# A change to a kernel

A Trainium2 kernel in raw Bass. Each change is traced through the code before it is run; then its result is given, and at the end why.

## The inputs

From the reference program:

~~~python
kernel_name = 'mk_prb_d1_jaxref_r4_78d7f6'
_drawn_inputs = setup_inputs
def setup_inputs(seed: int=0):
    np.random.seed(seed)
    _w = jnp.asarray
    def _L0_attn_setup():
        import jax, jax.numpy as jnp
        import numpy as np
        D_MODEL = 256
        D_STATE = 16
        D_CONV = 4
        EXPAND = 2
        D_INNER = D_MODEL * EXPAND
        B_SZ = 2
        SEQ = 1024
        key = jax.random.key(seed)
        ks = jax.random.split(key, 11)
        rn = lambda i, shape, scale=1.0: jax.random.normal(ks[i], shape, jnp.float32) * scale
        return {'x': rn(0, (B_SZ, SEQ, D_MODEL)), 'W_in': rn(1, (D_MODEL, D_INNER), D_MODEL ** (-0.5)), 'b_in': rn(2, (D_INNER,), 0.01), 'conv_w': rn(3, (D_INNER, 1, D_CONV), 0.1), 'conv_b': rn(4, (D_INNER,), 0.01), 'A': rn(5, (D_STATE, D_STATE), 0.1), 'Bp': rn(6, (D_STATE,)), 'Cp': rn(7, (D_STATE,)), 'Dp': rn(8, (1,)), 'W_out': rn(9, (D_INNER, D_MODEL), D_INNER ** (-0.5)), 'b_out': rn(10, (D_MODEL,), 0.01)}
    _L0_attn_in = _L0_attn_setup()
    def _L0_ffn_setup():
        import jax, jax.numpy as jnp
        import numpy as np
        NUM_HEADS = 16
        TOP_K = 2
        key = jax.random.key(seed)
        ks = jax.random.split(key, 5)
        B, S, D, E = (4, 512, 256, 8)
        scale = 0.02
        return {'x': jax.random.normal(ks[0], (B, S, D), dtype=jnp.float32), 'W_qkv': jax.random.normal(ks[1], (D, 3 * D), dtype=jnp.float32) * scale, 'b_qkv': jnp.zeros((3 * D,), dtype=jnp.float32), 'W_gate': jax.random.normal(ks[2], (D, E), dtype=jnp.float32) * scale, 'b_gate': jnp.zeros((E,), dtype=jnp.float32), 'W_experts': jax.random.normal(ks[3], (E, D, D), dtype=jnp.float32) * scale, 'b_experts': jnp.zeros((E, D), dtype=jnp.float32)}
    _L0_ffn_in = _L0_ffn_setup()
    _d = {'L0_attn_x': _L0_attn_in['x'], 'L0_attn_W_in': _L0_attn_in['W_in'], 'L0_attn_b_in': _L0_attn_in['b_in'], 'L0_attn_conv_w': _L0_attn_in['conv_w'], 'L0_attn_conv_b': _L0_attn_in['conv_b'], 'L0_attn_A': _L0_attn_in['A'], 'L0_attn_Bp': _L0_attn_in['Bp'], 'L0_attn_Cp': _L0_attn_in['Cp'], 'L0_attn_Dp': _L0_attn_in['Dp'], 'L0_attn_W_out': _L0_attn_in['W_out'], 'L0_attn_b_out': _L0_attn_in['b_out'], 'L0_ffn_W_qkv': _L0_ffn_in['W_qkv'], 'L0_ffn_b_qkv': _L0_ffn_in['b_qkv'], 'L0_ffn_W_gate': _L0_ffn_in['W_gate'], 'L0_ffn_b_gate': _L0_ffn_in['b_gate'], 'L0_ffn_W_experts': _L0_ffn_in['W_experts'], 'L0_ffn_b_experts': _L0_ffn_in['b_experts']}
    _x0 = _d['L0_attn_x']
    _d['L0_attn_x'] = jax.random.normal(jax.random.fold_in(jax.random.key(seed), 1), (8, 512, 256), dtype=_x0.dtype)
    del _x0
    return _d
def setup_inputs(seed=0):
    import zlib
    import numpy as np
    out = dict(_drawn_inputs(seed))
    spreads = {'L0_ffn_b_qkv': (0.0, 0.1),
     'L0_ffn_b_gate': (0.0, 0.273),
     'L0_ffn_b_experts': (0.0, 0.361)}
    factors = {'L0_attn_b_in': 8.0, 'L0_attn_b_out': 6.082, 'L0_ffn_W_qkv': 4.433}
    for name, (base, spread) in spreads.items():
        noise = np.random.default_rng([zlib.crc32(name.encode()), seed]).standard_normal(out[name].shape)
        drawn = base * np.exp(spread * noise) if base else spread * noise
        out[name] = jnp.asarray(drawn.astype(out[name].dtype))
    for name, factor in factors.items():
        out[name] = (out[name] * factor).astype(out[name].dtype)
    return out
~~~

## The kernel

This version passes the check below. Parts that the changes do not touch are left out, as marked.

~~~python
from collections import namedtuple
from contextlib import ExitStack
import concourse.bass as bass
from concourse import mybir
F32 = mybir.dt.float32
F32R = mybir.dt.float32r
ALU = mybir.AluOpType
ACT = mybir.ActivationFunctionType
AX = mybir.AxisListType
NB = 8
NG = 4 * NB
# ... lines 12 to 17 stand in the diff
W_E = (W_E0, W_E1, W_E2, W_E3)
Unit = namedtuple("Unit", "kind b i t read bank use frees item before")
COST = {"T": 0.45, "V": 0.75, "Q": 1.42, "Z": 2.05, "Y": 1.42, "C": 0.45, "M": 1.42, "O": 1.5, "B": 0.25, "D": 1.42,
        "X": 0.15, "P": 0.45}
VECTOR = {"T": {1: 0.7}, "V": {1: 0.2}, "Q": {1: 0.8}, "Z": {1: 1.4}, "P": {1: 0.7}, "X": {1: 0.3},
          "Y": {2: 1.1, 3: 1.1, 4: 1.1, 5: 1.1, 6: 0.85}}
WANTED = {("T", i): -30 for i in range(2)}
WANTED.update({("V", i): -30 for i in range(4)})
WANTED.update({("Z", i): -20 for i in range(2)})
WANTED.update({("Q", i): -30 for i in range(4)})
WANTED.update({("Y", i): 4 * i - 8 for i in range(4)})
# ... lines 29 to 39 stand in the diff
    todo = [(k, b, i) for b in range(NB) for k, i in WANTED if b == 0 or k != "B"]
    todo = sorted((u for u in todo if u not in at), key=lambda u: 32 * u[1] + WANTED[u[0], u[2]])
    vector = [1.25 * (0 <= t < STEPS) for t in range(END + 40)]
    def load(kind, b, i, t):
        for k, us in VECTOR.get(kind, {}).items():
            vector[t + k] += us
        if (kind, i) == ("V", 3):
            for k in (3, 4, 5, 6):
                vector[t + k] += 0.6
    def after(key, k):
# ... lines 50 to 56 stand in the diff
            return max(after(("T", b, 1), 1), 32 * b - 10 if i < 2 else 32 * b + 6 if b else 7)
        if kind == "B":
            return 5
        if kind == "Z":
            return max(xh[b] + 5, 4) if b in xh else END
        if kind == "Y":
            t = after(("Z", b, 1), 1) if i == 0 else after(("Y", b, i - 1), 4)
            return max(t, after(("B", 0, 3), 1)) if b == 0 else t
        if kind in "CM":
            return after(("V", b, 3), 8 if kind == "M" else 9)
        return max(after(("Y", b, i // 2 * 2 + 1), 9), after(("C", b, 0), 1))
# ... lines 68 to 74 stand in the diff
        spent = min(spent, 0.0) + max(left / max(last - t, 1), vector[t]) - fixed(t) - sum(COST[u[0]] for u in row)
        for u in row:
            load(*u, t)
        g, rest = divmod(t - 8, 8)
        if rest == 0 and 0 <= g < NG:
            row.append(("X", g // 4, g))
            load(*row[-1], t)
            spent -= COST["X"]
        g, rest = divmod(t - LAG - 9, 8)
        if rest == 0 and 0 <= g < NG:
            row.append(("P", g // 4, g))
            load(*row[-1], t)
            spent -= COST["P"]
        while spent > 0:
# ... lines 89 to 92 left out
            for u in [u, ("Z", u[1], 1)] if u[0] == "Z" else [u]:
                row.append(u)
                at[u] = t
                spent -= COST[u[0]]
# ... lines 97 to 100 left out
            if u[0] == "Y" and u[2] == 3:
                xh[u[1] + 1] = max(ln[u[1] + 1] + 5, t + 1)
                ln[u[1] + 2] = max(32 * u[1] + 64 - 29, xh[u[1] + 1] + 1)
                for k, us in ((0, 1.2), (1, 1.2), (3, 0.85), (4, 0.85)):
                    vector[ln[u[1] + 2] + k] += us
    assert not todo, todo
    for b in range(NB):
        assert max(at["Q", b, 0], at["Q", b, 1]) < 32 * b - 5 + 7 * (b == 0)
        assert max(at["Q", b, 2], at["Q", b, 3]) < 32 * b + 11
        assert b == 0 or at["C", b - 1, 0] < at["V", b, 3] + 6
        assert b < 2 or at["M", b - 2, 15] < at["V", b, 3] + 6
        assert b == 0 or xh[b - 1] + 4 < ln[b] + 5 and at["T", b - 1, 1] < ln[b] + 3
    units, n, item, uses, frees, held = {}, 0, 0, [0] * 3, [0] * 3, [None] * 3
    used, free = [-9] * 3, [-9] * 3
    for t, row in steps.items():
        units[t] = []
        for k, (kind, b, i) in enumerate(row):
# ... lines 118 to 123 left out
            if kind == "Z":
                free[bank] = END if i == 0 else t
                if i == 1:
                    free[units[t][-1].bank] = t
            item += 2 * (kind in "MO")
            held[bank] = u
            units[t].append(u)
# ... lines 131 to 137 stand in the diff
        ("c", "POOL", 5), ("h0", "POOL", 5), ("h1", "POOL", 5), ("l", "DVE", 6)]
ON = {name: on for name, on, _ in GATE}
def gate_at(t, engine):
    for b in range(NB):
        for name, on, late in GATE:
            if on == engine and UNIT["V", b, 3].t + 1 + late == t:
# ... lines 144 to 148 left out
def store_at(b):
    return max(UNIT["P", b, 4 * b + 3].read + 1, UNIT["M", b, 15].read + 2, UNIT["O", b, 3].read + 2)
# ... lines 151 to 155 left out
def program(nc, x, wqk, bqk, wqk0, bqk0, wvg, bv, bg, win, bin_, cw, cwt, cb, A, AT_, Bp, Cp, Dp, wout, bout, wexp, bexp, out):
    ctx = ExitStack()
    with ctx:
        def sb(name, shape, dt=F32):
            return ctx.enter_context(nc.sbuf_tensor(name, shape, dt))
        def sem(name):
            return ctx.enter_context(nc.semaphore(name))
        def F(ap):
            return ap.bitcast(F32)
        PS = [ctx.enter_context(nc.psum_tensor(f"PS{i}", [128, 512], F32)) for i in range(4)]
        OB, FB = PS[0], PS[1:4]
        SB = ctx.enter_context(nc.psum_tensor("SB", [128, 2, 512], F32))
        TB = ctx.enter_context(nc.psum_tensor("TB", [128, 2, 512], F32))
        qst = sb("qst", [128, 3, 2, 512], F32R)
        kst = sb("kst", [128, 3, 2, 512], F32R)
        Pt = sb("Pt", [128, NP, 2, 512])
        uc = sb("uc", [128, 2, 512])
        with ExitStack() as start:
            raw2 = start.enter_context(nc.sbuf_tensor("raw2", [128, 2, 512], F32))
            raw3 = start.enter_context(nc.sbuf_tensor("raw3", [128, 2, 512], F32))
            tiny = start.enter_context(nc.sbuf_tensor("tiny", [128, 4, 512], F32))
            kprow = start.enter_context(nc.sbuf_tensor("kprow", [128, 768], F32))
            halves = start.enter_context(nc.sbuf_tensor("halves", [128, 2, 256], F32R))
            sst = start.enter_context(nc.sbuf_tensor("sst", [128, 512], F32R))
# ... lines 180 to 193 left out
        wouth = sb("wouth", [128, 4, 256], F32R)
        woutl = sb("woutl", [128, 4, 256], F32R)
        weh = sb("weh", [128, 2, 2048], F32R)
        wel = sb("wel", [128, 2, 2048], F32R)
        Rh = sb("Rh", [128, 640], F32R)
        Rl = sb("Rl", [128, 640], F32R)
        Bt = sb("Bt", [128, 4, 512])
        V = sb("V", [128, 2, 4, 16, 17])
        acc = sb("acc", [128, 3, 4, 256])
        xn = sb("xn", [128, 4, 256])
        xh = sb("xh", [128, 1024], F32R)
# ... lines 205 to 224 left out
        at = sb("at", [128, 256])
# ... lines 226 to 233 left out
        sraw = tiny[0:68, 0, :]
        bwr = tiny[0:68, 1, :]
        cbr = tiny[0:68, 2, :]
        binr = tiny[0:68, 3, :]
        bst = halves[0:68, :, :].rearrange("p a c -> p (a c)")
# ... lines 239 to 246 left out
        Rraw = ys[:, :, :].rearrange("p a c -> p (a c)")[:, 0:640]
# ... lines 248 to 253 left out
        s_c = [sem(f"const_in{i}") for i in range(12)]
# ... lines 255 to 259 left out
        s_bt, s_srs = sem("bias_rows_in"), sem("step_rows_in")
# ... lines 261 to 267 left out
        s_ex, s_mh, s_ot = sem("exp_done"), sem("max_hi"), sem("ot_copied")
        s_xTh, s_V, s_qkh, s_zh = sem("xT_hi"), sem("V_copied"), sem("qk_hi"), sem("z_hi")
        s_th, s_yh, s_xh, s_mc = sem("tanh_done"), sem("y_hi"), sem("x_hi"), sem("mt_filled")
        s_pm0, s_Rh, s_bh = sem("decay_done"), sem("R_hi"), sem("b_hi")
        s_dh, s_sh, s_wh = sem("first_stack_hi"), sem("step_rows_hi"), sem("bias_products_hi")
        s_lo = [sem(f"w_lo{i}") for i in range(9)]
        s_init = sem("vector_init")
        s_mx = sem("max_done")
        s_bn, s_ag, s_ve, s_xn = sem("bn_done"), sem("aggr_done"), sem("var_done"), sem("xn_done")
        s_cv, s_y, s_rc = sem("conv_taps"), sem("y_done"), sem("recip_done")
        s_kv, s_kp, s_Rl = sem("krylov_copied"), sem("kernel_row"), sem("R_lo")
        s_bw, s_bl = sem("bias_products"), sem("b_lo")
        s_kz, s_dl, s_sl = sem("krylov_zeroed"), sem("first_stack_lo"), sem("bias_stacks_lo")
# ... lines 281 to 287 left out
        stages = [
            (mt[:, :, :].rearrange("p a c -> p (a c)").rearrange("p (k n) -> p k n", k=2), wqk, wqkh[:, :, :], wqkl[:, :, :], 1.0),
            (Pt[:, 1, :, :].rearrange("p a c -> p (a c)")[:, 0:528].rearrange("p (k n) -> p k n", k=2), wvg,
             wvh[:, :, :], wvl[:, :, :], 1.0),
# ... lines 292 to 298 stand in the diff
        ]
        small = [
            (am[:, 0, :], A), (am[:, 1, :], AT_), (V0[0:16, 0:1], Bp.rearrange("(p o) -> p o", o=1)),
# ... lines 302 to 306 left out
        C_A, C_AT, C_BP, C_CP, C_DP, C_BQ, C_BG, C_CW, C_D0, C_CR, C_CC, C_BQ0 = range(12)
        def full(kind, b, i):
            u = UNIT[kind, b, i]
            return s_full[u.bank], u.use
        def freed(kind, b, i):
            u = UNIT[kind, b, i]
# ... lines 313 to 323 left out
        def half_stack(e, g, h, s):
# ... lines 325 to 328 left out
            else:
                e.wait_ge(s_pad, 2 * g + 2)
                e.wait_ge(*full("D", 0, 3))
            src = slice(p, p + 32)
            for w, stack, low in ((0, qst, 2), (1, kst, 1)):
                e.wait_ge(s_qkh, 4 * b + 2 * half + w + 1)
                for k in [n for n in range(3) if n != low] + [low]:
# ... lines 336 to 338 left out
                    e.dma_start(F(stack[dst, r, :, :]), F((qkl if k == low else qkh)[src, w, :])).then_inc(s, 16)
        def shifted_rows(e, k, s):
            p = (0, 64, 8, 72, 16, 80, 24, 88)[k]
            src = kp[p:p + 1, :]
            e.dma_start(Rraw[16 * k:16 * k + 16, :],
                        bass.AP(src.tensor, src.offset + 128 - 16 * k, [[src.ap[0][0], 1], [-1, 16], [1, 640]])).then_inc(s, 16)
        def step_rows(e, p, s):
# ... lines 346 to 351 stand in the diff
            def three(P, pairs, start=True, stop=True):
                n, k, ins = 3 * len(pairs), 0, None
                for (lh, ll), (rh, rl) in pairs:
# ... lines 355 to 358 left out
            def unit(u):
# ... lines 360 to 362 left out
                if u.kind == "X":
                    e.wait_ge(s_mx, 8 * i + 8)
# ... lines 365 to 371 left out
                elif u.kind == "T":
# ... lines 373 to 378 left out
                elif u.kind == "V":
                    if i == 0:
                        e.wait_ge(*freed("T", b, 1))
                        if b == 0:
                            e.wait_ge(s_lo[W_VG], 1)
# ... lines 384 to 386 left out
                elif u.kind == "Q":
                    half, w = divmod(i, 2)
                    if i == 0:
                        e.wait_ge(*freed("T", b, 1))
                        if b == 0:
                            e.wait_ge(s_lo[W_QK], 1)
# ... lines 393 to 395 left out
                elif u.kind == "D":
                    if i == 0:
                        e.wait_ge(*freed("T", 0, 1))
                        e.wait_ge(s_lo[W_Q0], 1)
# ... lines 400 to 402 left out
                elif u.kind == "Z":
                    if i == 0:
                        e.wait_ge(s_xl, 4 * b + 4)
                        if b == 0:
                            e.wait_ge(s_Rl, 1)
# ... lines 408 to 413 left out
                elif u.kind == "Y":
                    if i == 0:
                        e.wait_ge(*freed("Z", b, 1))
                        if b == 0:
                            e.wait_ge(s_lo[W_IN], 1)
# ... lines 419 to 425 left out
                elif u.kind == "M":
                    a, e2 = i % 4, i // 4
                    if b == 0 and a == 0:
                        e.wait_ge(s_lo[W_E[e2]], 1)
# ... lines 430 to 432 left out
                elif u.kind == "O":
                    half, a2 = divmod(i, 2)
                    if a2 == 0:
                        e.wait_ge(s_yl, 4 * b + 2 * half + 2)
                        if half == 0:
                            e.wait_ge(*freed("C", b, 0))
                            if b == 0:
                                e.wait_ge(s_be, 48)
                                e.wait_ge(s_lo[W_OUT], 4)
                    for a in (2 * a2, 2 * a2 + 1):
# ... lines 443 to 446 left out
                        ins = three(o, [((yh[:, 2 * half + k, ts], yl[:, 2 * half + k, ts]),
                                         (wouth[:, 2 * half + k, :], woutl[:, 2 * half + k, :])) for k in range(2)],
                                    start=(half == 1))
                elif u.kind == "B":
                    if i == 0:
                        e.wait_ge(s_sl, 2)
                    ins = e.matmul(P[:, :], bst[:, 128 * i:128 * i + 128], sst[0:68, :], start=True, stop=True)
                ins.then_inc(s_full[u.bank], 1)
            def krylov(s):
                P = TB[:, s % 2, :]
                m = 1 << s
                pw, pt = Pm[:, s % 2, 0:17], Pm[:, s % 2, 17:34]
                if s == 0:
                    e.wait_ge(s_pm0, 2)
                    for c in (C_BP, C_D0, C_CR, C_CC):
                        e.wait_ge(s_c[c], 16)
                else:
                    e.wait_ge(s_kv, 2 * s)
                ins = e.matmul(P[0:17, 0:m], pt, V0[:, 0:m], start=True, stop=True)
                if s < 8:
                    e.matmul(P[0:17, 256:273], pt, pw, start=True, stop=True)
                    ins = e.matmul(P[0:17, 273:290], pw, pt, start=True, stop=True)
                ins.then_inc(s_kx, 1)
            def score(t):
                g, a, jj = t // 8, t % 8 // 2, t % 2
                if t:
                    e.wait_ge(s_mx, t)
                if t in (0, 1):
                    e.wait_ge(*freed("D", 0, 2 * t + 1))
                elif t % 8 == 0:
                    e.wait_ge(*stacked(g))
                for h in range(2):
                    rows = slice(64 * h, 64 * h + 48)
                    ins = e.matmul(SB[:, h, :], qst[rows, g % 3, jj, 128 * a:128 * a + 128], kst[rows, g % 3, jj, :],
                                   start=True, stop=True)
# ... lines 482 to 489 stand in the diff
                if t % 8 == 0:
# ... lines 491 to 497 stand in the diff
                g, a = m // 4, m % 4
                e.wait_ge(s_ex, 2 * m + 2)
                if a == 0:
# ... lines 501 to 507 left out
                for j in range(4):
                    ins = e.matmul(OB[32 * j:32 * j + 17, :], V[:, g // 4 % 2, a, 4 * (g % 4) + j, :],
                                   Pt[:, (2 * m + j % 2) % NP, j // 2, :], start=(a == 0), stop=(a == 3))
                ins.then_inc(s_PV, 1)
            def idle_turns(n):
                for _ in range(n):
# ... lines 514 to 520 stand in the diff
            for t in range(-1, END):
                if 0 <= t < STEPS:
                    score(t)
                if LAG <= t < STEPS + LAG:
                    turned(t - LAG)
                m, odd = divmod(t - LAG - 2, 2)
                if odd == 0 and 0 <= m < STEPS // 2:
                    values(m)
                for u in AT[t]:
                    unit(u)
                    if t == -1:
# ... lines 532 to 537 stand in the diff
                        e.matmul(TB[:, 1, :], ct, V0[:, :], start=True, stop=True).then_inc(s_kr, 1)
                if 0 <= t < 8 and not AT[t]:
                    idle_turns(4)
        @block.scalar
        def _(e):
            def split(w):
                stg, src, hi, lo, sc = stages[w]
                e.wait_ge(s_w[w], 16)
                e.activation(hi, stg, ACT.Copy, scale=sc).then_inc(s_hi[w], 1)
            def mt_copy(item, P, scale=None):
                if item >= NM:
                    e.wait_ge(s_mt, item - NM + 1)
                elif item == 0:
                    e.wait_ge(s_lo[W_QK], 1)
                if scale is None:
                    return e.copy(mt[:, item % NM, :], P)
                return e.activation(mt[:, item % NM, :], P, ACT.Copy, scale=scale)
            def unit(u):
# ... lines 556 to 559 left out
                if u.kind == "X":
                    if i:
                        e.wait_ge(*max_rows(i - 1))
                    e.copy(mh[:, :], P[0:16, 0:128]).then_inc(s_mh, 1)
                elif u.kind == "T":
                    if b == 1 and i == 0:
                        e.wait_ge(s_lo[W_E2], 1)
                        e.wait_ge(s_lo[W_E3], 1)
                    e.copy(xTh[b % 2][:, i, :], P[:, :]).then_inc(s_xTh, 1)
                elif u.kind == "V":
                    if b >= 2 and i == 0:
                        e.wait_ge(s_PV, 16 * (b - 1))
                    e.copy(V[:, b % 2, i, :, 0:16], P[:, 0:256].rearrange("p (h d) -> p h d", h=16)).then_inc(s_V, 1)
                elif u.kind == "Q":
                    half, w = divmod(i, 2)
                    g = 4 * b + 2 * half
                    if w == 0:
                        if g:
                            e.wait_ge(*stacked(g - 1))
                        else:
                            e.wait_ge(s_c[C_BQ], 16)
                    m = 2 * w + half
                    e.activation(qkh[:, w, :], P[:, :], ACT.Identity, bias=bq[:, m:m + 1]).then_inc(s_qkh, 1)
                elif u.kind == "D":
                    jj, w = divmod(i, 2)
                    if i == 0:
                        e.wait_ge(s_c[C_BQ0], 16)
                    if w == 0:
                        e.activation(qst[:, 0, jj, :], P[:, :], ACT.Identity, bias=bq0[:, jj:jj + 1]).then_inc(s_dh, 2)
                    else:
                        e.wait_ge(s_pad, 2)
                        for h in range(2):
                            r = slice(64 * h, 64 * h + 48)
                            e.activation(kst[r, 0, jj, :], P[r, :], ACT.Identity,
                                         bias=bq0[r, 2 + jj:3 + jj]).then_inc(s_dh, 1)
                elif u.kind == "Z":
                    e.wait_ge(*full("Z", b, 0))
                    for f in range(2):
                        e.copy(zh[:, f, :], FB[UNIT["Z", b, f].bank][:, :]).then_inc(s_zh, 1)
                elif u.kind == "Y":
# ... lines 600 to 607 stand in the diff
                        e.wait_ge(*full("O", b - 1, 1))
                    e.copy(cT[:, :], P[0:72, :]).then_inc(s_free[u.bank], 1)
                elif u.kind == "M":
# ... lines 611 to 619 left out
                elif u.kind == "B":
                    if i == 0:
                        e.wait_ge(s_lo[W_E0], 1)
                        e.wait_ge(s_lo[W_E1], 1)
                    e.copy(Bt[:, i, :], P[:, :]).then_inc(s_free[u.bank], 1)
            def tanh(b, d):
# ... lines 626 to 631 left out
                e.activation(th[:, :], ys[:, d % 2, :], ACT.Tanh, scale=0.5).then_inc(s_th, 1)
            def y_hi(b, d):
# ... lines 634 to 638 left out
                e.copy(yh[:, d, :], th[:, :]).then_inc(s_yh, 1)
            def x_hi(b, a):
# ... lines 641 to 643 left out
                e.copy(xhn[:, a, :], xn[:, a, :]).then_inc(s_xh, 1)
            def krylov(s):
                P = TB[:, s % 2, :]
                m = 1 << s
                e.wait_ge(s_kx, s + 1)
                if s < 8:
                    e.copy(Pm[:, (s + 1) % 2, :], P[0:17, 256:290]).then_inc(s_kv, 1)
                e.copy(V0[:, m:2 * m], P[0:17, 0:m]).then_inc(s_kv, 1)
            def at_start(t):
# ... lines 653 to 683 stand in the diff
            e.wait_ge(s_c[C_AT], 16)
            for k in range(2):
                e.activation(Pm[0:16, 0, 17 * k:17 * k + 16], am[:, k, :], ACT.Tanh).then_inc(s_pm0, 1)
            for s in range(2):
                krylov(s)
            split(W_Q0)
# ... lines 690 to 697 stand in the diff
                    if T >= NP:
# ... lines 699 to 705 stand in the diff
                    if g:
                        e.wait_ge(*full("P", (g - 1) // 4, g - 1))
                    else:
                        e.wait_ge(s_kr, 1)
                    e.copy(ot[:, :], OB[:, :]).then_inc(s_ot, 1)
                for u in late(t):
                    unit(u)
                    if t == -1:
                        for s in KRYLOV.get((u.kind, u.i), ()):
                            krylov(s)
# ... lines 716 to 721 stand in the diff
                        e.copy(kp[:, 256:768], TB[:, 1, :]).then_inc(s_kp, 1)
                        e.wait_ge(s_kp, 1)
                        e.wait_ge(s_c[C_DP], 16)
# ... lines 725 to 734 left out
                for b, name in gate_at(t, "ACT"):
                    e.wait_ge(*gate_done(b, "s"))
                    e.activation(G[:, 1, :, :], G[:, 0, :, :], ACT.Exp).then_inc(s_gate["ACT"], 1)
                at_start(t)
        @block.vector
        def _(e):
            def split(w):
                stg, src, hi, lo, sc = stages[w]
                e.wait_ge(s_hi[w], 1)
                if w == W_OUT:
                    for a in range(4):
                        e.scalar_tensor_tensor(out=lo[:, a, :], in0=stg[:, a, :], scalar=sc, in1=F(hi)[:, a, :],
                                               op0=ALU.mult, op1=ALU.subtract).then_inc(s_lo[w], 1)
                else:
                    e.tensor_tensor(lo, stg, F(hi), ALU.subtract).then_inc(s_lo[w], 1)
            def conv(b, d, s):
                y, v, n = ys[:, d % 2, :], uc[:, d % 2, :], 4 * b + d
                if s == 0:
# ... lines 753 to 755 left out
                    else:
                        e.wait_ge(s_Rl, 1)
                        if n == 0:
                            e.wait_ge(s_c[C_CW], 16)
# ... lines 760 to 768 left out
            def unit(u):
                P, b, i = FB[u.bank], u.b, u.i
                if u.kind == "X":
                    e.wait_ge(s_mh, i + 1)
                    ins = e.tensor_tensor(ml[:, :], P[0:16, 0:128], F(mh[:, :]), ALU.subtract)
                elif u.kind == "P":
                    return normalise(i)
                elif u.kind == "T":
                    e.wait_ge(s_xTh, 2 * b + i + 1)
                    ins = e.tensor_tensor(xTl[b % 2][:, i, :], P[:, :], F(xTh[b % 2][:, i, :]), ALU.subtract)
                elif u.kind == "V":
                    e.wait_ge(s_V, 4 * b + i + 1)
                    if i == 0:
                        if b:
                            e.wait_ge(*gate_done(b - 1, "c"))
                        else:
                            e.wait_ge(s_c[C_BG], 16)
                    ins = e.tensor_tensor(G[:, 0, i, :], P[:, 256:264], bgb[:, :], ALU.add)
                elif u.kind == "Q":
                    half, w = divmod(i, 2)
                    m = 2 * w + half
                    e.wait_ge(s_qkh, 4 * b + i + 1)
                    ins = e.scalar_tensor_tensor(out=qkl[:, w, :], in0=P[:, :], scalar=bq[:, m:m + 1],
                                                 in1=F(qkh[:, w, :]), op0=ALU.add, op1=ALU.subtract)
                elif u.kind == "Z" and i == 1:
                    for f in range(2):
                        v = UNIT["Z", b, f]
                        e.wait_ge(s_zh, 2 * b + f + 1)
                        e.tensor_tensor(zl[:, f, :], FB[v.bank][:, :], F(zh[:, f, :]),
                                        ALU.subtract).then_inc(s_free[v.bank], 1)
                    return
                elif u.kind == "D":
                    jj, w = divmod(i, 2)
                    stack = (qst, kst)[w]
                    for h in range(2):
                        r = slice(64 * h + 32 - 32 * w, 64 * h + 48 - 32 * w)
                        e.wait_ge(s_dh, 2 * i + 2 if w == 0 else 2 * i + h + 1)
                        ins = e.scalar_tensor_tensor(out=stack[r, 0, jj, :], in0=P[r, :],
                                                     scalar=bq0[r, 2 * w + jj:2 * w + jj + 1],
                                                     in1=F(stack[r, 0, jj, :]), op0=ALU.add, op1=ALU.subtract)
                        if h == 0:
                            ins.then_inc(s_dl, 1)
                else:
                    return
                ins.then_inc(s_free[u.bank], 1)
            def normalise(g):
# ... lines 815 to 823 left out
                e.tensor_tensor(at[:, :].rearrange("p (a c) -> p a c", c=16), O4[:, :, 0:16],
                                rc[:, :].unsqueeze(2).to_broadcast([128, 16, 16]),
                                ALU.mult).then_inc(s_free[u.bank], 1)
            def gate(b, name):
                def bc(v):
                    return v.unsqueeze(2).to_broadcast([128, 4, 8])
                def after(*names):
                    for k in names:
                        e.wait_ge(*gate_done(b, k))
                src = 2 if name in ("x0", "q0") else 0
                if name == "m":
                    for a in range(4):
                        e.wait_ge(*freed("V", b, a))
# ... lines 837 to 846 left out
                elif name[0] == "q":
                    after("x" + name[1])
                    ins = e.tensor_tensor(G[:, 3, :, :], G[:, src, :, :], bc(g4[:, 3, :]), ALU.is_ge)
                elif name[0] == "y":
                    after("w" + name[1])
                    ins = e.tensor_reduce(g4[:, 4, :], G[:, 3, :, :], AX.X, ALU.max)
                elif name[0] == "k":
                    after("y" + name[1])
                    ins = e.tensor_tensor(G[:, 4 + int(name[1]), :, :], G[:, 3, :, :], bc(g4[:, 4, :]), ALU.is_equal)
                elif name == "d":
                    after("k0")
                    ins = e.scalar_tensor_tensor(out=G[:, 0, :, :], in0=G[:, 4, :, :], scalar=-2.0, in1=G[:, 2, :, :],
                                                 op0=ALU.mult, op1=ALU.add)
                else:
                    after("h0", "h1")
                    if b == 0:
                        e.wait_ge(s_init, 4)
                    ins = e.tensor_tensor(cst[:, :, 20:28], cpad[:, b % 2, :, :], F(cst[:, :, 0:8]), ALU.subtract)
                ins.then_inc(s_gate["DVE"], 1)
            def layer_norm(b, k):
                if 0 <= k < 4:
# ... lines 868 to 872 left out
                    e.bn_stats(st6[:, k, :], acc[:, b % 3, k, :]).then_inc(s_bn, 1)
                    e.wait_ge(s_bn, 4 * b + k + 1)
                    e.bn_aggr(mv[:, k, :], st6[:, k, :]).then_inc(s_ag, 1)
                if k == 3:
                    e.wait_ge(s_ag, 4 * b + 4)
                    e.tensor_scalar(ve[:, :], mv[:, :, 1], 1e-5, None, ALU.add).then_inc(s_ve, 1)
                if 5 <= k < 9:
                    a = k - 5
                    if a == 0:
                        e.wait_ge(s_rs, b + 1)
                        if b:
                            e.wait_ge(s_xl, 4 * b)
                            e.wait_ge(*full("T", b - 1, 1))
# ... lines 886 to 912 stand in the diff
                e.wait_ge(s_S, t + 1)
                if t % 8 == 0 and g >= 2:
                    e.wait_ge(*full("X", (g - 2) // 4, g - 2))
                e.tensor_reduce(mx[:, g % 2, 0:2, 4 * jj + a], SB[:, :, :], AX.X, ALU.max).then_inc(s_mx, 1)
            e.memset(Pm[:, 0, :], 0.0).then_inc(s_kz, 1)
            e.memset(V0[:, 0:1], 0.0).then_inc(s_kz, 1)
            e.wait_ge(s_kz, 1)
            for c in (16, 33):
                e.memset(Pm[:, 0, c:c + 1], 1.0).then_inc(s_kz, 1)
            e.wait_ge(s_kz, 3)
            e.memset(Pm[0:16, 0, 16:17], 0.0).then_inc(s_kz, 1)
            e.memset(OB[:, :], 0.0).then_inc(s_init, 1)
            e.memset(F(cst[:, :, :]), 0.0).then_inc(s_init, 1)
            e.memset(F(be[:, :]), 0.0).then_inc(s_init, 1)
            e.wait_ge(s_init, 2)
            e.memset(F(cst[:, :, 0:28]), 1.0).then_inc(s_init, 1)
            e.memset(mx[:, :, :, :], 0.0).then_inc(s_init, 1)
            for k in range(9):
# ... lines 931 to 943 stand in the diff
                        split(W_VG)
                for b, d in y_read(t - 5):
                    e.wait_ge(s_th, 4 * b + d + 1)
                    e.scalar_tensor_tensor(out=th[:, :], in0=th[:, :], scalar=1.0, in1=ys[:, d % 2, :], op0=ALU.add,
                                           op1=ALU.mult).then_inc(s_y, 1)
# ... lines 949 to 959 left out
        def _(e):
            last = {}
            def acc_settled(b, a):
                if (b, a) in last:
                    e.wait_ge(*last[b, a])
                else:
                    e.wait_ge(s_xn, 4 * b + a + 1)
            def grow(item, b, a):
                e.wait_ge(s_mc, item + 1)
                acc_settled(b, a)
                v = acc[:, b % 3, a, :]
                e.tensor_tensor(v, v, mt[:, item % NM, :], ALU.add).then_inc(s_mt, 1)
                last[b, a] = s_mt, item + 1
            def add_attention(g):
                b, c = g // 4, 64 * (g % 4)
                v = acc[:, b % 3, :, c:c + 64]
# ... lines 976 to 978 left out
                e.tensor_tensor(v, v, at[:, :].rearrange("p (a c) -> p a c", a=4), ALU.add).then_inc(s_ad, 1)
                for a in range(4):
                    last[b, a] = s_ad, g + 1
            def gate(b, name):
# ... lines 983 to 1000 left out
                elif name == "c":
                    e.wait_ge(*gate_done(b, "t"))
                    if b >= 2:
                        e.wait_ge(s_mc, UNIT["M", b - 2, 15].item + 2)
# ... lines 1005 to 1013 left out
            def split(w):
                stg, src, hi, lo, sc = stages[w]
                e.wait_ge(s_hi[w], 1)
                e.tensor_tensor(lo, stg, F(hi), ALU.subtract).then_inc(s_lo[w], 1)
            def unit(u):
                if u.kind in "MO":
                    for k in range(2):
                        grow(u.item + k, u.b, u.i % 4 if u.kind == "M" else 2 * (u.i % 2) + k)
                elif u.kind == "P":
                    add_attention(u.i)
# ... lines 1024 to 1032 left out
            for h in range(2):
                e.memset(F(kst[64 * h + 32:64 * h + 64, 0, :, :]), -1.0).then_inc(s_pad, 1)
# ... lines 1035 to 1042 left out
            e.wait_ge(s_c[C_CP], 16)
            e.tensor_copy(ct[0:16, :], cpc[:, 0:1].to_broadcast([16, 128])).then_inc(s_ct, 1)
            e.wait_ge(s_xn, 4)
            for r in (1, 2):
                for h in range(2):
                    e.memset(F(kst[64 * h + 32:64 * h + 64, r, :, :]), -1.0).then_inc(s_pad, 1)
                    e.wait_ge(s_pad, 2 * r + h + 1)
            for k in range(8):
# ... lines 1051 to 1056 stand in the diff
            for t in range(-1, END + 1):
                for b in range(NB):
                    a = t - XH[b] - 1
                    if 0 <= a < 4:
                        e.wait_ge(s_xh, 4 * b + a + 1)
                        e.tensor_tensor(xln[:, a, :], xn[:, a, :], F(xhn[:, a, :]), ALU.subtract).then_inc(s_xl, 1)
                for u in early(t) + late(t):
                    unit(u)
                for b, name in gate_at(t, "POOL"):
                    gate(b, name)
                for b in range(1, NB):
                    if t == LN[b] + 2:
# ... lines 1069 to 1076 stand in the diff
                        e.wait_ge(*full("B", 0, 3))
                        e.wait_ge(s_be, 48)
                    e.tensor_tensor(yl[:, d, :], th[:, :], F(yh[:, d, :]), ALU.subtract).then_inc(s_yl, 1)
        @block.sync
        def _(e):
            def load_const(c):
                e.dma_start(*small[c]).then_inc(s_c[c], 16)
            def load_w(w):
                e.dma_start(stages[w][0], kp_rows(stages[w][1])).then_inc(s_w[w], 16)
            def load_x(b):
                e.dma_start(acc[:, b % 3, :, :], x[b].rearrange("(a p) d -> p a d", p=128)).then_inc(s_x[b % 3], 16)
# ... lines 1088 to 1090 left out
            def max_row(g):
                e.wait_ge(*freed("X", g // 4, g))
                for h in range(2):
                    for k, m in enumerate((mh, ml)):
                        row = slice(64 * h + 48 + k, 64 * h + 49 + k)
                        e.dma_start(F(qst[row, g % 3, :, :]), F(m[8 * h:8 * h + 8, :])).then_inc(s_mr[g % 3], 16)
            def store(b):
                e.wait_ge(s_ad, 4 * b + 4)
                e.wait_ge(s_mt, max(UNIT["O", b, 3].item, UNIT["M", b, 15].item) + 2)
                e.dma_start(out[b].rearrange("(a p) d -> p a d", p=128), acc[:, b % 3, :, :]).then_inc(s_out, 16)
            for a in range(4):
                e.dma_start(acc[:, 0, a, :], x[0, 128 * a:128 * a + 128, :]).then_inc(s_x0[a], 16)
# ... lines 1103 to 1105 left out
            load_w(W_E0)
            load_w(W_E1)
            e.wait_ge(s_tz, 1)
            for p in (0, 32, 64):
                e.dma_start(bwr[p:p + 4, :], cwt).then_inc(s_bt, 16)
                e.dma_start(cbr[p + 3:p + 4, :], cb).then_inc(s_bt, 16)
                e.dma_start(binr[p:p + 4, :], bin_).then_inc(s_bt, 16)
            for part, src in ((slice(96, 104), bexp), (slice(104, 105), bout), (slice(105, 106), bv)):
                e.dma_start(tiny[part, 2, 0:256], src).then_inc(s_br, 16)
            load_x(1)
            for w in (W_IN, W_E2, W_OUT, W_E3):
                load_w(w)
            e.wait_ge(s_kp, 3)
            for k in range(4):
                shifted_rows(e, k, s_rr[0])
# ... lines 1121 to 1131 stand in the diff
                    for part, src in ((slice(0, 10), bhi), (slice(10, 20), blo), (slice(20, 28), bhi[0:8, :])):
                        e.dma_start(F(be[part, :]), F(src)).then_inc(s_be, 16)
                g, rest = divmod(t - 8, 8)
                if rest == 0 and 0 <= g < NG:
                    max_row(g)
                for b in range(NB):
                    if t == store_at(b):
                        store(b)
                        if b + 3 < NB:
                            e.wait_ge(s_out, 16 * b + 16)
                            load_x(b + 3)
            e.wait_ge(s_out, 16 * NB)
def kernel(**inputs):
# ... lines 1145 to 1153 left out
    lay = {
        "x": t["L0_attn_x"],
        "wqk": heads(wqkv[:, 0:512]),
        "bqk": heads(bqkv[0:512]).reshape(4, 128).T,
# ... lines 1158 to 1167 left out
        "cwt": t["L0_attn_conv_w"].T,
# ... lines 1169 to 1189 left out
~~~

## The check

Each version is built for the chip and then run in the instruction-level simulator with its race detector on. The run must end, and the outputs must be finite and agree with the reference within bounds. A version can fail by a data race, a semaphore race, a deadlock, NaN or inf, wrong values, a read of memory that it has not written, or a refusal by the build. The simulator fills memory that was never written with NaN and refuses most reads of bytes that still belong to an earlier tile. The race detector takes semaphore waits and drains, with what follows from them, as order. Queue order serves between TensorE's matmuls and transposes, except in the row-tile case below; on another engine it does not order a compute instruction's write after an earlier compute instruction's read, whatever the distance. It also counts as data races, when nothing orders them, two engines on one PSUM bank and 32-partition quadrant, reads included; two matmuls from different row tiles of one tiling mode into one bank and quadrant; and two Pool instructions in which different Q7 cores both read or both write the same 16 partitions, the cores being counted from each operand's start partition. A wait on an engine's compute instruction covers its earlier compute instructions. Most reads of SBUF or PSUM bytes last written under another tensor's name are refused, padding included.

## Change 1, to the kernel above

~~~diff
--- before.py
+++ after.py
@@ -12,6 +12,7 @@
 STEPS = 8 * NG
 LAG = 11
 END = STEPS + LAG + 5
+FREE = STEPS - LAG + 1
 NP = 3
 NM = 4
 W_QK, W_VG, W_E0, W_E1, W_IN, W_OUT, W_E2, W_E3, W_Q0 = range(9)
@@ -29,11 +30,11 @@
 WANTED.update({("M", i): 2 * i for i in range(16)})
 WANTED.update({("O", i): i // 2 * 8 + 6 + i % 2 * 2 for i in range(4)})
 WANTED.update({("C", 0): -12, ("B", 0): -10, ("B", 1): -10, ("B", 2): -10, ("B", 3): -10})
-FIRST = {-1: [("T", 0), ("T", 1), ("D", 0), ("D", 1), ("D", 2), ("D", 3), ("V", 0)], 0: [("V", 1), ("V", 2), ("V", 3)],
+FIRST = {-1: [("T", 0), ("T", 1), ("D", 0), ("D", 1), ("D", 2), ("D", 3)], 0: [("V", 0), ("V", 1), ("V", 2), ("V", 3)],
          1: [("Q", 0), ("Q", 1)]}
 def plan():
     steps = {t: [] for t in range(-2, END + 1)}
-    at, xh, ln = {}, {0: -1}, {0: -1, 1: 2}
+    at, xh, ln = {}, {0: -1}, {0: -1, 1: 5}
     for t, row in FIRST.items():
         steps[t] = [(k, 0, i) for k, i in row]
         at.update({u: t for u in steps[t]})
@@ -50,7 +51,7 @@
         return at[key] + k if key in at else END
     def soonest(kind, b, i):
         if kind == "T":
-            return max([ln.get(b, END) + 5, 7] + [after(("M", b - 2, n), 1) for n in range(16) if b >= 2])
+            return max([ln.get(b, END) + 5, 9] + [after(("M", b - 2, n), 1) for n in range(16) if b >= 2])
         if kind == "V":
             return max(after(("T", b, 1), 1), 32 * b - 18 if b > 1 else 0)
         if kind == "Q":
@@ -68,7 +69,7 @@
     def fixed(t):
         pairs = (0 <= t < STEPS) + (LAG <= t < STEPS + LAG)
         return 0.45 * pairs + 1.05 * (LAG + 2 <= t < STEPS + LAG + 2 and (t - LAG) % 2 == 0)
-    last, spent = STEPS + LAG - 3, 0.0
+    last, spent = STEPS + LAG - 1, 0.0
     for t in range(END):
         row = steps[t]
         left = sum(COST[u[0]] for u in todo) + sum(fixed(n) + (COST["X"] + COST["P"]) / 8 for n in range(t, last))
@@ -131,7 +132,7 @@
     return units, xh, ln
 AT, XH, LN = plan()
 UNIT = {(u.kind, u.b, u.i): u for units in AT.values() for u in units}
-KRYLOV = {("T", 1): (2, 3), ("D", 0): (4,), ("D", 1): (5,), ("D", 2): (6,), ("D", 3): (7,), ("V", 0): (8,)}
+KRYLOV = {("T", 1): (2, 3), ("D", 0): (4,), ("D", 1): (5,), ("D", 2): (6,), ("D", 3): (7,)}
 GATE = [("m", "DVE", 0), ("s", "POOL", 0), ("e", "ACT", 1), ("z", "DVE", 2), ("r", "DVE", 2), ("g", "POOL", 2),
         ("x0", "DVE", 3), ("q0", "DVE", 3), ("w0", "POOL", 3), ("y0", "DVE", 4), ("k0", "DVE", 4), ("d", "DVE", 4),
         ("x1", "DVE", 4), ("q1", "DVE", 4), ("w1", "POOL", 4), ("y1", "DVE", 5), ("k1", "DVE", 5), ("t", "POOL", 5),
@@ -292,7 +293,7 @@
             (Bt[:, 0:2, :], wexp[:, 0:512], weh[:, :, 0:512], wel[:, :, 0:512], 1.0),
             (Bt[:, 2:4, :], wexp[:, 512:1024], weh[:, :, 512:1024], wel[:, :, 512:1024], 1.0),
             (Pt[:, 2, :, :], win, winh[:, :, :], winl[:, :, :], 1.0),
-            (uc[:, :, :].rearrange("p a c -> p (a c)").rearrange("p (k n) -> p k n", k=4), wout, wouth[:, :, :], woutl[:, :, :], 0.5),
+            (acc[:, 2, :, :], wout, wouth[:, :, :], woutl[:, :, :], 0.5),
             (raw2[:, :, :], wexp[:, 1024:1536], weh[:, :, 1024:1536], wel[:, :, 1024:1536], 1.0),
             (raw3[:, :, :], wexp[:, 1536:2048], weh[:, :, 1536:2048], wel[:, :, 1536:2048], 1.0),
             (Pt[:, 0, :, :], wqk0, wq0h, wq0l, 1.0),
@@ -346,6 +347,8 @@
             src = kp[32:33, :]
             e.dma_start(sraw[p:p + 4, :],
                         bass.AP(src.tensor, src.offset + 253, [[src.ap[0][0], 1], [1, 4], [1, 512]])).then_inc(s, 16)
+        def turned_bank(t):
+            return SB if t >= FREE and (t - FREE) % 2 == 0 else TB
         block = ctx.enter_context(nc.Block())
         @block.tensor
         def _(e):
@@ -482,8 +485,10 @@
                 ins.then_inc(s_S, 1)
             def turned(t):
                 g, a, jj = t // 8, t % 8 // 2, t % 2
-                if t:
-                    e.wait_ge(s_ex, t)
+                if t == FREE:
+                    e.wait_ge(s_mx, STEPS)
+                elif t:
+                    e.wait_ge(s_ex, t - (t > FREE))
                 else:
                     e.wait_ge(s_kp, 1)
                     e.wait_ge(s_pad, 2)
@@ -491,7 +496,7 @@
                     e.wait_ge(*max_rows(g))
                 for h in range(2):
                     rows = slice(64 * h, 64 * h + 50)
-                    ins = e.matmul(TB[:, h, :], kst[rows, g % 3, jj, 128 * a:128 * a + 128], qst[rows, g % 3, jj, :],
+                    ins = e.matmul(turned_bank(t)[:, h, :], kst[rows, g % 3, jj, 128 * a:128 * a + 128], qst[rows, g % 3, jj, :],
                                    start=True, stop=True)
                 ins.then_inc(s_ST, 1)
             def values(m):
@@ -514,7 +519,7 @@
                     e.matmul(OB[:, 0:128], ident[:, :], ident[:, :], start=True, stop=True)
             e.wait_ge(s_id, 2)
             e.wait_ge(s_init, 1)
-            idle_turns(10)
+            idle_turns(16)
             for s in range(2):
                 krylov(s)
                 idle_turns(2)
@@ -532,6 +537,8 @@
                         for s in KRYLOV.get((u.kind, u.i), ()):
                             krylov(s)
                             idle_turns(3 * (u.kind == "T"))
+                    if t == 0 and (u.kind, u.i) == ("V", 0):
+                        krylov(8)
                     if t == 0 and (u.kind, u.i) == ("V", 1):
                         e.wait_ge(s_kv, 17)
                         e.wait_ge(s_ct, 4)
@@ -600,8 +607,6 @@
                     n = 4 * b + i
                     if n >= 2:
                         e.wait_ge(s_cv, 4 * n - 4)
-                    else:
-                        e.wait_ge(s_lo[W_OUT], 4)
                     e.copy(uc[:, i % 2, :], P[:, :]).then_inc(s_free[u.bank], 1)
                 elif u.kind == "C":
                     if b:
@@ -653,31 +658,33 @@
                 if t == 0:
                     split(W_E0)
                 elif t == 1:
+                    e.wait_ge(s_bw, 2)
+                    e.copy(bst, bwr).then_inc(s_wh, 1)
                     split(W_E1)
                 elif t == 2:
-                    e.wait_ge(s_bw, 2)
-                    e.copy(bst, bwr).then_inc(s_wh, 1)
-                    split(W_E2)
-                elif t == 3:
                     e.wait_ge(s_rr[0], 64)
                     e.wait_ge(s_rr[1], 64)
                     e.copy(Rh[:, :], Rraw).then_inc(s_Rh, 1)
                     e.wait_ge(s_srs, 48)
                     e.copy(sst[0:68, :], sraw).then_inc(s_sh, 1)
+                elif t == 3:
+                    split(W_IN)
                 elif t == 4:
-                    split(W_IN)
+                    split(W_E2)
                 elif t == 5:
                     split(W_E3)
-                elif t == 6:
-                    split(W_OUT)
                 elif t == 8:
                     e.wait_ge(s_br, 48)
                     e.copy(bhi, braw).then_inc(s_bh, 1)
+                elif t == 12:
+                    split(W_OUT)
             for i in (C_A, C_AT):
                 e.dma_start(*small[i]).then_inc(s_c[i], 16)
+            e.wait_ge(s_kz, 5)
+            for i in (C_BP, C_CR):
+                e.dma_start(*small[i]).then_inc(s_c[i], 16)
             e.dma_start(stages[W_Q0][0], kp_rows(wqk0)).then_inc(s_w[W_Q0], 16)
-            e.wait_ge(s_kz, 5)
-            for i in (C_BP, C_CR, C_CC, C_D0, C_CP, C_DP):
+            for i in (C_CC, C_D0, C_CP, C_DP):
                 e.dma_start(*small[i]).then_inc(s_c[i], 16)
             e.dma_start(stages[W_VG][0], kp_rows(wvg)).then_inc(s_w[W_VG], 16)
             e.wait_ge(s_c[C_A], 16)
@@ -690,8 +697,6 @@
             for t in range(-1, END + 1):
                 for u in early(t):
                     unit(u)
-                    if t == 0:
-                        krylov(8)
                 T = t - LAG
                 if 0 <= T < STEPS:
                     e.wait_ge(s_ST, T + 1)
@@ -699,7 +704,7 @@
                         e.wait_ge(s_PV, (T - NP) // 2 + 1)
                     else:
                         e.wait_ge(s_lo[(W_Q0, W_VG, W_IN)[T]], 1)
-                    e.activation(Pt[:, T % NP, :, :], TB[:, :, :], ACT.Exp, scale=0.25).then_inc(s_ex, 1)
+                    e.activation(Pt[:, T % NP, :, :], turned_bank(T)[:, :, :], ACT.Exp, scale=0.25).then_inc(s_ex, 1)
                 g, rest = divmod(t - LAG - 8, 8)
                 if rest == 0 and 0 <= g < NG:
                     e.wait_ge(s_PV, 4 * g + 4)
@@ -716,6 +721,8 @@
                         if (u.kind, u.i) == ("T", 1):
                             split(W_VG)
                             split(W_QK)
+                    if t == 0 and (u.kind, u.i) == ("V", 0):
+                        krylov(8)
                     if t == 0 and (u.kind, u.i) == ("V", 1):
                         e.wait_ge(s_kr, 1)
                         e.wait_ge(s_id, 3)
@@ -886,27 +893,15 @@
                     e.tensor_scalar(xn[:, a, :], acc[:, b % 3, a, :], mv[:, a, 0:1], rs[:, a:a + 1], ALU.subtract,
                                     ALU.mult).then_inc(s_xn, 1)
             def at_start(t):
-                if t == 0:
-                    split(W_E0)
-                elif t == 1:
-                    e.wait_ge(s_bt, 144)
-                    e.tensor_tensor(bwr, bwr, binr, ALU.mult).then_inc(s_bw, 1)
-                    e.wait_ge(s_bw, 1)
-                    e.tensor_tensor(bwr, bwr, cbr, ALU.add).then_inc(s_bw, 1)
-                elif t == 2:
-                    e.wait_ge(s_wh, 1)
-                    e.tensor_tensor(bst[64:68, :], bwr[64:68, :], F(bst[64:68, :]), ALU.subtract).then_inc(s_sl, 1)
-                elif t == 3:
+                if t == 2:
                     e.wait_ge(s_Rh, 1)
                     e.tensor_tensor(Rl[:, :], Rraw, F(Rh[:, :]), ALU.subtract).then_inc(s_Rl, 1)
-                    e.wait_ge(s_sh, 1)
-                    e.tensor_tensor(sst[32:36, :], sraw[32:36, :], F(sst[32:36, :]), ALU.subtract).then_inc(s_sl, 1)
-                elif t == 4:
+                elif t == 3:
                     split(W_IN)
                 elif t == 8:
                     e.wait_ge(s_bh, 1)
                     e.tensor_tensor(blo, braw, F(bhi), ALU.subtract).then_inc(s_bl, 1)
-                elif t == 6:
+                elif t == 13:
                     split(W_OUT)
             def largest(t):
                 g, a, jj = t // 8, t % 8 // 2, t % 2
@@ -931,13 +926,16 @@
                 layer_norm(0, k)
             split(W_Q0)
             for t in range(-1, END + 1):
+                if t == 0:
+                    unit(UNIT["D", 0, 3])
                 if 0 <= t < STEPS:
                     largest(t)
                 for s in (3, 2, 1, 0):
                     for b, d in y_read(t - s - 1):
                         conv(b, d, s)
                 for u in early(t):
-                    unit(u)
+                    if u.kind != "D":
+                        unit(u)
                 for u in late(t):
                     unit(u)
                     if t == -1 and (u.kind, u.i) == ("T", 1):
@@ -1051,6 +1049,10 @@
                 e.memset(wr[:, k:k + 1], float(8 - k)).then_inc(s_wr, 1)
             e.memset(V[:, :, :, :, 16:17], 1.0).then_inc(s_pc, 1)
             split(W_QK)
+            e.wait_ge(s_bt, 144)
+            e.tensor_tensor(bwr, bwr, binr, ALU.mult).then_inc(s_bw, 1)
+            e.wait_ge(s_bw, 1)
+            e.tensor_tensor(bwr, bwr, cbr, ALU.add).then_inc(s_bw, 1)
             e.wait_ge(s_kp, 3)
             for k in range(4, 8):
                 shifted_rows(e, k, s_rr[1])
@@ -1069,8 +1071,19 @@
                         e.wait_ge(s_ve, b + 1)
                         e.wait_ge(s_xn, 4 * b)
                         e.tensor_tensor(rs[:, :], ve[:, :], mhalf[:, :], ALU.pow).then_inc(s_rs, 1)
-                if t in (1, 3, 5):
-                    split(W_E[t // 2 + 1])
+                if t == 1:
+                    split(W_E0)
+                elif t == 2:
+                    e.wait_ge(s_wh, 1)
+                    e.tensor_tensor(bst[64:68, :], bwr[64:68, :], F(bst[64:68, :]), ALU.subtract).then_inc(s_sl, 1)
+                    split(W_E1)
+                elif t == 3:
+                    e.wait_ge(s_sh, 1)
+                    e.tensor_tensor(sst[32:36, :], sraw[32:36, :], F(sst[32:36, :]), ALU.subtract).then_inc(s_sl, 1)
+                elif t == 4:
+                    split(W_E2)
+                elif t == 5:
+                    split(W_E3)
                 for b, d in y_read(t - 6):
                     e.wait_ge(s_yh, 4 * b + d + 1)
                     if b == 0 and d < 2:
@@ -1121,11 +1134,13 @@
             for p in (0, 32, 64):
                 step_rows(e, p, s_srs)
             stack(1)
-            load_x(2)
             for t in range(0, END + 2):
                 g, rest = divmod(t + 5, 8)
                 if rest == 0 and 2 <= g < NG:
                     stack(g)
+                if t == 16:
+                    e.wait_ge(s_lo[W_OUT], 4)
+                    load_x(2)
                 if t == 10:
                     e.wait_ge(s_bl, 1)
                     e.wait_ge(s_init, 3)
~~~

### Trace

1. The hunks, in order.
- `FREE = STEPS - LAG + 1` = 256 - 11 + 1 = 246.
- `FIRST`: V0 moves from row -1 to row 0, and row -1 now ends with ("D", 3). `ln[1]` goes 2→5, the T floor 7→9, and `last` grows by 2.
- `KRYLOV` loses ("V", 0): (8,).
- Staging for W_OUT moves from `uc` to `acc[:, 2]`.
- `turned_bank` picks SB or TB. `turned` gets new waits on `s_mx` and `s_ex`, and the exp reads `turned_bank(T)`.
- PE: more idle turns, and krylov(8) after V0 at t == 0.
- ACT: the `s_lo[W_OUT]` wait before the `uc` copy is removed, `at_start` is reordered, and the small loads are reordered. krylov(8) leaves the early loop for the late loop, behind V0.
- DVE: `at_start` is thinned, D3 is called explicitly at t == 0, and D is skipped in the early loop.
- Pool: takes the `bwr` products, the low stacks and the four expert splits.
- SP: `load_x(2)` moves to t == 16, behind `s_lo[W_OUT]` 4.

2. SB reuse. Could T = 246 overwrite scores still being read? It is issued at loop step 257, after score(255), and waits `e.wait_ge(s_mx, STEPS)`, so all 256 maxima are done. T = 247 goes to TB and waits `s_ex` ≥ 246, meaning exps 0..245 are complete, and 245 was the last TB reader. T = 248 goes to SB and waits 247, which covers exp(246), the SB reader. T = 255 goes to TB and waits 254, which covers exp(253). The two row tiles (h = 0, 1) write separate banks. ACT reads after `s_ST` T+1, and the maxima are ordered before that through PE. Both selections use the same function, so the banks agree. No bank conflict here.

3. W_OUT staging. `acc[:, 2, :, :]` is [128, 4, 256] F32, the shape of `wouth`. ACT reads it at t = 12 after `s_w`. DVE reads it at t = 13 after `s_hi` and increments `s_lo[W_OUT]` four times. SP overwrites it only after `e.wait_ge(s_lo[W_OUT], 4)`. SP's earlier waits for stacks 2 and the b_hi/b_lo products do not depend on batch 2. The first layer_norm of batch 2 is at 64 - 29 = 35 or later, after the load at 16. `uc` no longer holds weights, so dropping its wait exposes nothing.

4. Bias products on Pool. `bwr` is written after `s_bt` 144, then again after `s_bw` 1. ACT reads at `s_bw` 2 and increments `s_wh`. Pool waits `s_wh` 1 before it subtracts rows 64:68. ACT's sst copy at t = 2 precedes Pool's `s_sh` wait at t = 3. The B unit waits `s_sl` 2, and both increments now come from one engine. W_E0: ACT splits at t = 0 and Pool at t = 1; W_E1: 1 and 2; W_E2: 4 and 4; W_E3: 5 and 5. Each has its `s_hi` wait, with ACT the producer. All operands are SBUF, legal for Pool.

5. ACT start-up loads. BP and CR now wait `s_kz` 5 ahead of the W_Q0 load. DVE's five increments come from its opening memsets and need nothing from ACT, so there is no cycle.

6. The Krylov chain: does every PE krylov(s) still have its ACT partner? The PE side issues a unit and then `for s in KRYLOV.get(...)`: T1→2,3; D0→4; D1→5; D2→6; D3→7, all while t == -1. krylov(8) follows V0 at t == 0. PE waits `s_kv` ≥ 2s, and ACT's krylov(s) for s < 8 gives two increments.

The ACT side has 0 and 1 before the loop. Steps 2 to 7 come only from the `late(t)` loop under `if t == -1`. The early loop now reads just `for u in early(t): unit(u)`.

7. Is D3 in late(-1) or early(0)? The definitions of `early` and `late`, and the code that sets `read`, are left out. Printed lines constrain the answer. In the passing version row -1 ended in V0, and ACT ran krylov(8) inside the early loop at t == 0, once per early unit. V0 was therefore the one unit of row -1 read in the following step. Row -1 now ends in D3. The changed DVE code calls `unit(UNIT["D", 0, 3])` at t == 0 and excludes kind D from early(t), but leaves late(t) unfiltered. That is coherent only if D3 sits in early(0). Were D3 in late(-1), DVE would execute it twice and subtract from an already lowered stack, with an extra `s_free`. So the printed code places D3 in early(0).

8. Follow ACT with D3 in early(0). In late(-1) it handles T0, T1 with krylov 2 and 3, D0 with 4, D1 with 5, and D2 with 6. `s_kv` stands at 7 × 2 = 14. At t = 0, early gives unit(D3) alone: no `KRYLOV` lookup exists in that loop, and a late-loop lookup would also require t == -1. Then comes late(0): unit(V0), then `krylov(8)`, whose first action is `e.wait_ge(s_kx, 9)`.

Follow PE: D3 is issued, then krylov(7) waits `s_kv` ≥ 14, which is met, and makes `s_kx` 8. At t = 0, score(0) waits freed D1. V0 follows, then krylov(8) with `e.wait_ge(s_kv, 16)`. `s_kv` is 14, and the two missing increments belong to ACT's krylov(7), which is never issued. ACT needs `s_kx` 9, which only PE's krylov(8) gives. Neither can advance.

9. Could a left-out ACT line supply krylov(7)? The D branch of ACT's `unit` is printed whole and has no such call. The late loop up to V0's krylov(8) is printed too. The part left out after `kp` comes after the blocked instruction. The later wait `s_kv` 17 on PE also needs the pair from krylov(7).

10. Does DVE's new placement break the cycle or come first? D3 on DVE waits `s_dh` values from ACT's early(0), which complete; largest(0) then waits `s_S` 1, which score(0) supplies. DVE proceeds, yet nothing outside ACT increments `s_kv`. Without the chain `s_kr` and the kernel row never arrive, so SP and Pool stop at `s_kp` 3.

11. Weighing. The bank switch, the staging move and the Pool splits close on their waits. The fault is the Krylov step tied to D3, which moved into the early group where ACT issues no Krylov work. It is met at step 0 on every schedule, given step 7's reading. If D3 were instead late, its double run on DVE would spoil values. The forecast is a hang between PE and ACT at krylov(8).

Verdict before the run: it deadlocks (chance of passing: 12 in 100).

### Result

The version deadlocked.

~~~text
DeadlockException: Deadlock detected!
simulate(): machine quiescent with 28 timeline(s) still parked — deadlock:
  core 0 I-11080: parked on SemWait { wait: SyncWait { sync_type: semaphore, id: 197, ant_name: Some("kernel_row"), wait_mode: sem_ge_imm, wait_value: Some(3), wait_reg: None }, receive_overhead_ns: 0 }
  core 0 I-172: parked on SemWait { wait: SyncWait { sync_type: semaphore, id: 196, ant_name: Some("krylov_copied"), wait_mode: sem_ge_imm, wait_value: Some(16), wait_reg: None }, receive_overhead_ns: 29 }
  core 0 I-5254: parked on SemWait { wait: SyncWait { sync_type: semaphore, id: 147, ant_name: Some("krylov_mm"), wait_mode: sem_ge_imm, wait_value: Some(9), wait_reg: None }, receive_overhead_ns: 8 }
[cut]
~~~

## Trying a fix

Step 8 found it. PE is parked on `krylov_copied` 16 and ACT on `krylov_mm` 9, both in krylov(8); `kernel_row` 3 is downstream. ACT's early loop must supply krylov(7), after D3. The message is cut.

~~~diff
--- before.py
+++ after.py
@@ -698,4 +698,7 @@
                 for u in early(t):
                     unit(u)
+                    if t == 0:
+                        for s in KRYLOV.get((u.kind, u.i), ()):
+                            krylov(s)
                 T = t - LAG
                 if 0 <= T < STEPS:
~~~

After D3 the early loop finds (7,), waits `s_kx` 8, which PE's krylov(7) gives, and raises `s_kv` from 14 to 16. Both krylov(8) calls then go on, and `s_kv` reaches 17. D3 keeps its place on DVE. The hang hid later code: Pool's new subtracts at partitions 32 and 64 stand beside full-height splits without waits, so different Q7 cores may meet on 16 partitions. That is the main risk. Chance of passing: 72 in 100.

The patched version failed with a data race.

~~~text
RaceCondition: Serialization hazard (Pool instruction with Q7 core 4 reading SBUF partitions 64-79 then Pool instruction with Q7 core 0 reading SBUF partitions 64-79): the earlier instruction is Pool instruction #42 and engine Pool is only synchronized with Pool instructions through #33 when the current instruction issues; two Q7 cores both reading, or both writing, the same 16 SBUF partitions at the same time can corrupt data and hang the Pool engine (seen on trn2 hardware). Make the Pool engine wait for the earlier instruction's completion before it issues the current one.
Earlier instruction:
I-9598 :  PL TensorTensor wait:S[x_hi]>=3 out=[dt.float32r@xl_set+512:[[1024, 128], [1, 256]]] in=[dt.float32@xn_set+512:[[1024, 128], [1, 256]], dt.float32@xh_set+512:[[1024, 128], [1, 256]]] op=AluOpType.subtract  update:S[x_lo]++1
Current instruction:
[cut]
~~~

### A second try, on top of the first

The deadlock is gone; the run now shows a Pool race that it hid. Instruction #42, on `x_hi` 3, is the `xln` subtract with a = 2, at t = 2; Pool is synchronized only through #33. The current instruction is cut. It reads partitions 64-79 with core 0: that fits the change's `bst[64:68, :]` subtract, counted from partition 64, while the full-height one uses core 4. `s_wh` orders ACT, not Pool's own last subtract. `split(W_E1)` follows without a wait, so the slip repeats behind it. At t = 3 `sst[32:36, :]` repeats it at partition 32, after `xln` a = 3 and gate "g" (0 + 1 + 2 = 3). Each needs Pool's preceding instruction complete before it, and its own completion before the next: `s_xl` 3 and `s_sl` 1; gate "g" and `s_sl` 2.

~~~diff
--- before.py
+++ after.py
@@ -1079,9 +1079,13 @@
                 elif t == 2:
                     e.wait_ge(s_wh, 1)
+                    e.wait_ge(s_xl, 3)
                     e.tensor_tensor(bst[64:68, :], bwr[64:68, :], F(bst[64:68, :]), ALU.subtract).then_inc(s_sl, 1)
+                    e.wait_ge(s_sl, 1)
                     split(W_E1)
                 elif t == 3:
                     e.wait_ge(s_sh, 1)
+                    e.wait_ge(*gate_done(0, "g"))
                     e.tensor_tensor(sst[32:36, :], sraw[32:36, :], F(sst[32:36, :]), ALU.subtract).then_inc(s_sl, 1)
+                    e.wait_ge(s_sl, 2)
                 elif t == 4:
                     split(W_E2)
~~~

Every added wait is for something Pool has issued earlier in its own order, so none can close a cycle. Pool alone raises `s_xl` and `s_sl`, and the waits cover its earlier instructions too. The two short subtracts then run alone on their partitions. The risk is the left-out code: gate "g" must be Pool's last work before the second subtract at t = 3, and its count comes from a helper not printed. A later hidden fault is also possible. Chance of passing: 82 in 100.

The patched version passed the check.

The run confirms both repairs together: ACT's krylov(7) ends the deadlock, and the waits cure Pool's race (the patched version was not run on a chip). Neither subtract's waits were tested alone. That gate "g" is Pool's last work before the `sst` subtract rests partly on left-out lines. The patch keeps both subtracts on Pool and gives up their overlap with neighbouring Pool work. DVE, which ran them before the change, is another place.

## Why change 1 failed

Every awaited increment needs an instruction that is issued; the code and the first message give this rule. Before the change V0 was likely the deferred unit: the early loop called `krylov(8)` at t == 0, while D3's lookup ran in the late loop. A chip would hang too, because the instruction that makes the missing increments is not in the program.

The second rule comes from the check and the second message: two Pool instructions in which different Q7 cores read, or write, the same 16 partitions need a wait or an explicit drain between them. Cores count from each operand's start partition, and Pool's program order is no barrier between them; the GPSIMD page of the Trainium skill states the latter. Before the change the two short subtracts ran on DVE, outside this rule.

The trace in hindsight. Step 8 decided the deadlock, on the placement reached in step 7: 14 increments against a wait for 16, and 8 against a wait for 9. Step 7 rested on the left-out `early` and `late` and inferred D3's place from the DVE edits; the deadlock, and its end once the early loop looked up `KRYLOV` at t == 0, bear that reading out. Step 11's alternative, D3 run twice on DVE, did not arise.

Step 4 closed the work moved to Pool on waits and operand memory, without testing which Q7 cores serve partitions 64 to 67 and 32 to 35 in neighbouring instructions. Step 11's claim that the Pool splits "close on their waits" passed over the same point. The first try's run reported a race on partitions 64-79 that the deadlock had hidden, with the current instruction cut; no message named partitions 32 to 35. The patched version passes with waits around both subtracts. Step 1 also says that Pool takes the four expert splits: Pool made three of them before the change, and only `W_E0` moved to it.

To carry over. When a change shifts which unit is last in a software-pipelined row, check on each engine that the side work keyed to that unit is still issued in the loop and step where that engine now handles it, and count the chain's semaphore on both sides. When it moves work on a few partitions to Pool, count the Q7 cores from each operand's start partition and compare them with those of every Pool instruction that no wait separates from it.
